# A change to a kernel

A Trainium2 kernel in raw Bass. Each change is traced through the code before it is run; then its result is given, and at the end why.

## The inputs

From the reference program:

~~~python
kernel_name = 'mk_adj_resnorm_d2_adj_r2_9cea06'
~~~

The reference program's inputs, by name, type and shape:

~~~text
x: float32 [4096, 128]
adj: float32 [4096, 4096]
L0_gnn_W1: float32 [128, 128]
L0_gnn_b1: float32 [128]
L0_gnn_W2: float32 [128, 128]
L0_gnn_b2: float32 [128]
L1_gnn_W1: float32 [128, 128]
L1_gnn_b1: float32 [128]
L1_gnn_W2: float32 [128, 128]
L1_gnn_b2: float32 [128]
~~~

## The kernel

This version passes the check below. Parts that the changes do not touch are left out, as marked.

~~~python
from contextlib import ExitStack
import concourse.bass as bass
from concourse import mybir
F32 = mybir.dt.float32
F32R = mybir.dt.float32r
BF16 = mybir.dt.bfloat16
U32 = mybir.dt.uint32
ALU = mybir.AluOpType
ACT = mybir.ActivationFunctionType
AX_X = mybir.AxisListType.X
P = 128
N = 4096
D = 128
NB = N // P
CW = 512
NC = N // CW
RB = CW // P
NU = 4
UB = NB // NU
UW = UB * CW
SB = 2
SUBS = NB // SB
SW = SB * CW
RING = 4
SPU = UB // SB
HB = 4
# ... lines 27 to 33 stand in the diff
EPS_NORM = 1e-5
EPS_DIST = 1e-10
SLOPE = 0.1
def chunks(eng, body, stages, first_stages, first_prev):
    body(0, 0, first_stages, first_prev)
    with eng.Fori(0, NC // 2 - 1) as k:
# ... lines 40 to 45 stand in the diff
            stage(prev, par)
def build(nc, x, adj, w1, b1, w2, b2, w3, b3, w4, b4, out):
    ctx = ExitStack()
    with ctx:
        def sb(name, shape, dt=F32):
            return ctx.enter_context(nc.sbuf_tensor(name, shape, dt))
        def sem(name):
            return ctx.enter_context(nc.semaphore(name))
        adjT = nc.dram_tensor("adjT", [NC, P, NB * CW], F32, kind="Internal").ap()
        scaled_rows = nc.dram_tensor("scaled_rows", [N, D], F32, kind="Internal").ap()
        stream = sb("stream", [P, NU, UW])
        high = sb("high", [P, RING, SW], F32R)
        low = sb("low", [P, RING, SW], F32R)
        op_hi = [sb(f"op_hi{i}", [P, N], F32R) for i in range(2)]
        op_lo = [sb(f"op_lo{i}", [P, N], F32R) for i in range(2)]
        xs = sb("xs", [P, NB, D])
        work = sb("work", [P, 2, HW])
        tmp_a = sb("tmp_a", [P, CW])
# ... lines 64 to 73 stand in the diff
        pick = sb("pick", [96, P], BF16)
        part = sb("part", [P, NU, NB])
        row_sum = sb("row_sum", [P, NB])
        root = sb("root", [P, NB])
        d_col = sb("d_col", [P, NB])
        sq_col = sb("sq_col", [P, NB])
        top_val = sb("top_val", [P, 2, TOP])
        top_idx = sb("top_idx", [P, 2, TOP], U32)
        near_val = sb("near_val", [P, NB, NK])
        near_idx = sb("near_idx", [P, NB, NK], U32)
        idx_now = sb("idx_now", [P, 2, 2, NK], U32)
        s_sum = sb("s_sum", [P, NB])
        stats = sb("stats", [P, RB, 6])
        moments = sb("moments", [P, RB, 2])
        std = sb("std", [P, RB])
        rstd = sb("rstd", [P, RB])
        eps_norm = sb("eps_norm", [P, 1])
        eps_dist = sb("eps_dist", [P, 1])
        ps = ctx.enter_context(nc.psum_tensor("ps", [P, 8, CW], F32))
# ... lines 93 to 98 stand in the diff
        op_lo_f = [t[:, :].bitcast(F32) for t in op_lo]
        high_f = high[:, :, :].bitcast(F32)
        consts_set = sem("consts_set")
        ident_zero = sem("ident_zero")
        passed = sem("passed")
        inputs_in = sem("inputs_in")
        unit_in = [sem(f"unit_in{q}") for q in range(NU)]
        turned = sem("turned")
        turned_out = sem("turned_out")
        turned_stored = [sem(f"turned_stored{i}") for i in range(2)]
        unit_summed = sem("unit_summed")
        sums_step = sem("sums_step")
        root_done = sem("root_done")
        scaled = sem("scaled")
        scaled_hi = sem("scaled_hi")
        scaled_lo = sem("scaled_lo")
        z_hi = sem("z_hi")
        z_lo = sem("z_lo")
        high_made = sem("high_made")
        low_made = sem("low_made")
# ... lines 119 to 130 stand in the diff
        sq_rest = sem("sq_rest")
        sq_second = sem("sq_second")
        sq_stored = sem("sq_stored")
        gram_l_made = sem("gram_l_made")
        gram_ready = sem("gram_ready")
        gram_out = sem("gram_out")
# ... lines 137 to 166 left out
        FREE = 2
        NORM = 3
        LOADS = 9
        block = ctx.enter_context(nc.Block())
        def bank(par):
            return ps[:, par, :]
        def fixed(eng):
            eng.sem_inc(passed, 1)
        def quarter(b, n=RB):
            return slice(b * n, b * n + n)
        @block.sync
        def _(sp):
# ... lines 179 to 186 stand in the diff
                sp.dma_start(stream[:, q, :].rearrange("p (r j) -> p r j", r=RB), src).then_inc(unit_in[q], 16)
            for q in range(NU):
# ... lines 189 to 219 stand in the diff
                        fixed(sp)
                        sp.wait_ge(low_made, SUBS * c + (SUBS * NC * k + SPU * (q - 3)))
                        fixed(sp)
                        load_turned(c, q)
# ... lines 224 to 242 stand in the diff
                    for s in range(SUBS):
                        run_stage(before, s, prev, 1 - par)
                        if isinstance(c, int) and c == 0:
                            operand_ready(s)
                        n = SUBS * NC * k + s + 1
                        pe.wait_ge(high_made, SUBS * c + n)
                        for m in range(SB):
                            jb = s * SB + m
                            cols = slice(jb * P, (jb + 1) * P)
                            a_hi = high[:, s % RING, m * CW:(m + 1) * CW]
                            mm(bank(par), op_hi[op][:, cols], a_hi, start=jb == 0, stop=False)
                            mm(bank(par), op_lo[op][:, cols], a_hi, start=False, stop=False)
                        pe.wait_ge(low_made, SUBS * c + n)
                        for m in range(SB):
                            jb = s * SB + m
                            last = mm(bank(par), op_hi[op][:, jb * P:(jb + 1) * P],
                                      low[:, s % RING, m * CW:(m + 1) * CW], start=False,
                                      stop=jb == NB - 1 and before_end is None)
                        last.then_inc(sub_used, 1)
                    if before_end is not None:
                        before_end(c, par)
                chunks(pe, body, stages, first_stages, NC - 1)
            def finish(stages):
                for s in sorted(stages):
                    run_stage(stages, s, NC - 1, 1)
            def by_quarter(sem, first):
                def wait(s):
                    if s % (SUBS // 4) == 0:
                        pe.wait_ge(sem, first + s // (SUBS // 4) + 1)
                return wait
            def by_chunk(sem):
                def wait(s):
# ... lines 275 to 295 stand in the diff
                for par in range(2):
                    pe.wait_ge(gram_l_made, 2 * k + (par + 1))
                    g_hi, g_lo = high[:, par, 0:P], high[:, par, P:2 * P]
                    for j in range(NC):
                        if j % (NC // 2) == 0:
                            pe.wait_ge(gram_out, 4 * k + (2 * par + j // (NC // 2) + 1))
                        cols = slice(j * CW, (j + 1) * CW)
                        mm(ps[:, j, :], g_hi, op_hi[1][:, cols], start=True, stop=False)
                        mm(ps[:, j, :], g_lo, op_hi[1][:, cols], start=False, stop=False)
                        mm(ps[:, j, :], g_hi, op_lo[1][:, cols], start=False, stop=False)
                        last = mm(ps[:, j, :], pick[:, :], sq_row[:, cols], start=False, stop=True)
                        if j % (NC // 2) == NC // 2 - 1:
                            last.then_inc(gram_ready, 1)
            pe.wait_ge(gram_out, 2 * NB + FREE)
            def add_neighbours(c, par):
# ... lines 311 to 314 left out
                last.then_inc(t_joined, 1)
            def linear2(b, par):
                pe.wait_ge(acc_taken, b + (NC + 1 + FREE))
                for r in range(RB):
                    last = mm(ps[:, 2, r * P:(r + 1) * P], tmp_a[:, r * P:(r + 1) * P], w_sb[:, 1, :],
                              start=True, stop=True)
                last.then_inc(out_lin, 1)
            def turn_x1(b, par):
                pe.wait_ge(x1_made, b + 1)
                for r in range(RB):
                    last = nc.tensor.transpose(ps[:, 3, r * P:(r + 1) * P], tmp_b[:, r * P:(r + 1) * P], ident[:, :])
                last.then_inc(x1_turned, 1)
            def linear3(b, par):
                pe.wait_ge(x1_turned_out, b + 1)
                for r in range(RB):
                    last = mm(ps[:, 4, r * P:(r + 1) * P], tmp_c[:, r * P:(r + 1) * P], w_sb[:, 2, :],
# ... lines 331 to 337 stand in the diff
                    last = mm(ps[:, 2, r * P:(r + 1) * P], tmp_a[:, r * P:(r + 1) * P], w_sb[:, 3, :],
                              start=True, stop=True)
                last.then_inc(v_ready, 1)
            stages2 = {2: [linear4]}
            a_pass(2, 1, by_chunk(feat_lo), stages2, stages1)
            def turn_h(b, par):
                pe.wait_ge(acc_taken, b + (3 * NC + 1 + FREE))
                for r in range(RB):
                    last = nc.tensor.transpose(ps[:, 3, r * P:(r + 1) * P], tmp_a[:, r * P:(r + 1) * P], ident[:, :])
                last.then_inc(h_turned, 1)
            stages3 = {2: [turn_h]}
            a_pass(3, 0, by_chunk(v_lo), stages3, stages2)
            finish(stages3)
# ... lines 351 to 378 stand in the diff
                        run_stage(before, s, prev, 1 - par)
# ... lines 380 to 426 stand in the diff
                for h in range(2):
                    act.wait_ge(gram_ready, 2 * QB * g + (2 * i + h + 1))
                    fixed(act)
                    act_fn(rows[:, par, h * HW:(h + 1) * HW].rearrange("p (m i) -> p m i", m=HB),
                           ps[:, h * HB:(h + 1) * HB, :], ACT.Relu, bias=sq_col[:, bass.ds(QB * g + i, 1)],
                           scale=-1.0).then_inc(gram_out, 1)
                act.wait_ge(gram_out, 2 * QB * g + (2 * i + 2 + FREE))
                act_fn(rows[:, par, HW:2 * HW], rows[:, par, HW:2 * HW], ACT.Copy, scale=-1.0).then_inc(row_second, 1)
            def quarter_s(g):
                vals = near_val[:, bass.ds(g * QB, QB), :]
                act.wait_ge(near_kept, QB * g + (QB + FREE))
                fixed(act)
                act_fn(vals, vals, ACT.Sqrt, bias=eps_dist[:, :], scale=-2.0).then_inc(s_made, 1)
                act.wait_ge(s_made, 3 * g + 1)
                fixed(act)
                act_fn(vals, vals, ACT.Exp, scale=-0.5).then_inc(s_made, 1)
# ... lines 443 to 462 left out
            def deviation(pass3):
                def stage(b, par):
                    act.wait_ge(var_ready, b + (NC * pass3 + 1))
                    act_fn(std[:, :], moments[:, :, 1], ACT.Sqrt, bias=eps_norm[:, :]).then_inc(std_ready, 1)
                return stage
# ... lines 468 to 472 left out
            def keep_x1_turned(b, par):
                act.wait_ge(x1_turned, b + 1)
                act_fn(tmp_c[:, :], ps[:, 3, :], ACT.Copy).then_inc(x1_turned_out, 1)
            def feat_high(b, par):
                act.wait_ge(feat_ready, b + 1)
                fixed(act)
                act_fn(op_hi[1][:, bass.ds(b * CW, CW)], ps[:, 4, :], ACT.Copy).then_inc(feat_hi, 1)
            stages1 = {4: [take_acc1], 10: [deviation(0)], 12: [keep_x1], 13: [keep_x1_turned], 15: [feat_high]}
            last_quarter = {4: [lambda b, par: quarter_s(3), lambda b, par: quarter_root(3),
                                lambda b, par: quarter_high(3)]}
            a_pass(1, stages1, last_quarter, None)
            def hidden(k, col):
                def stage(b, par):
                    act.wait_ge(sub_used, SUBS * b + SUBS * (NC * k + 1))
                    act_fn(tmp_a[:, :], bank(par), ACT.Relu, bias=b_col[:, col:col + 1]).then_inc(acc_taken, 1)
                return stage
            def v_high(b, par):
# ... lines 490 to 502 stand in the diff
        @block.vector
# ... lines 504 to 536 stand in the diff
                        run_stage(before, s, prev, 1 - par)
                        if s == SUBS:
                            break
                        dve.wait_ge(high_made, SUBS * c + (SUBS * NC * k + s + 1))
                        v.tensor_tensor(low[:, s % RING, :], stream[:, s // SPU, (s % SPU) * SW:(s % SPU + 1) * SW],
                                        high_f[:, s % RING, :], ALU.subtract).then_inc(low_made, 1)
                chunks(dve, body, stages, first_stages, first_prev)
# ... lines 544 to 579 stand in the diff
                fixed(dve)
                dve.wait_ge(row_first, QB * g + (i + 1))
                fixed(dve)
                dve.wait_ge(row_second, QB * g + (i + 1))
                fixed(dve)
                v.max(out=top_val[:, par, :], in_=rows[:, par, :]).then_inc(top_found, 1)
                dve.wait_ge(top_found, QB * g + (i + 1))
                fixed(dve)
                v.max_index(top_idx[:, par, :], top_val[:, par, :], rows[:, par, :]).then_inc(idx_found, 1)
            def quarter_sums(g):
                cols = bass.ds(g * QB, QB)
                dve.wait_ge(s_made, 3 * g + 2)
                v.tensor_reduce(out=s_sum[:, cols], in_=near_val[:, cols, :], axis=AX_X, op=ALU.add).then_inc(near_step, 1)
                dve.wait_ge(near_step, 3 * g + 1)
                v.tensor_tensor(row_sum[:, cols], row_sum[:, cols], s_sum[:, cols], ALU.add).then_inc(near_step, 1)
            def quarter_scale(g):
                cols = bass.ds(g * QB, QB)
                dve.wait_ge(s_made, 3 * g + 3)
                v.reciprocal(d_col[:, cols], root[:, cols]).then_inc(near_step, 1)
                dve.wait_ge(near_step, 3 * g + 3)
                if not (isinstance(g, int) and g == 0):
                    dve.wait_ge(scaled_stored, 16 * g)
                v.tensor_tensor(scaled_x.rearrange("p (b d) -> p b d", d=D), xs[:, cols, :],
# ... lines 603 to 609 stand in the diff
                    search(g, i)
                    if before is not None and i in (1, 3, 5):
                        {1: quarter_sums, 3: quarter_scale, 5: quarter_low}[i](before)
            search_quarter(0, None)
            search_quarter(1, 0)
            with dve.Fori(1, 3) as g:
                search_quarter(g + 1, g)
            def normalise(pass3, source, made):
                def step(b, i):
                    dve.wait_ge(norm_step, NORM * b + (NORM * NC * pass3 + i))
                def first(b, par):
# ... lines 621 to 624 left out
                    last.then_inc(norm_step, 1)
# ... lines 626 to 673 left out
        def _(pool):
# ... lines 675 to 705 left out
            pool.wait_ge(z_lo, NC)
            for par in range(2):
                gram_left(par, par)
            def add_b2(q):
                pool.wait_ge(scaled, q + 1)
                g.tensor_tensor(xs[:, q * QB:(q + 1) * QB, :], xs[:, q * QB:(q + 1) * QB, :],
                                b2_all[:, :].unsqueeze(1).to_broadcast([P, QB, D]), ALU.add).then_inc(biased, 1)
            for q in range(4):
# ... lines 714 to 716 left out
                with pool.Fori(QB // 2 * q + (q == 0), QB // 2 * (q + 1) - (q == 3)) as k:
                    for par in range(2):
                        gram_block(2 * k + par, par)
                if q:
                    add_b2(q - 1)
            for par in range(2):
# ... lines 723 to 729 stand in the diff
                fixed(pool)
                for r in range(2):
                    for m in range(NK):
                        g.indirect_dma_start(out=gath[:, s, r, m, :], out_offset=None, in_=scaled_rows,
                                             in_offset=bass.IndirectOffsetOnAxis(ap=idx_now[:, s, r, m:m + 1], axis=0)
                                             ).then_inc(gathered[s], 16)
            def combine(c, half, par):
                both = gath[:, half, :, :, :]
                pool.wait_ge(gathered[half], 16 * 2 * NK * (c + 1))
                g.tensor_tensor(both, both, near_val[:, bass.ds(c * RB + 2 * half, 2), :].unsqueeze(3)
                                .to_broadcast([P, 2, NK, D]), ALU.mult).then_inc(pool_step, 1)
                pool.wait_ge(pool_step, 4 * c + (2 * half + 1))
                g.tensor_tensor(both[:, :, 0:2, :], both[:, :, 0:2, :], both[:, :, 2:4, :], ALU.add).then_inc(pool_step, 1)
                pool.wait_ge(pool_step, 4 * c + (2 * half + 2))
                g.tensor_tensor(t_rows[:, par, 2 * half:2 * half + 2, :], both[:, :, 0, :], both[:, :, 1, :],
                                ALU.add).then_inc(t_made, 1)
# ... lines 746 to 761 left out
def kernel(**inputs):
# ... lines 763 to 767 left out
    for name in _INS:
        a = np.ascontiguousarray(inputs[name])
        arrays[f"in_{name}"] = a
        args.append(nc.dram_tensor(f"in_{name}", a.shape, mb.dt.from_np(a.dtype), kind="ExternalInput").ap())
    args.append(nc.dram_tensor("out_x", (N, D), F32, kind="ExternalOutput").ap())
# ... lines 773 to 775 left out
~~~

## The check

Each version is built for the chip and then run in the instruction-level simulator with its race detector on. The run must end, and the outputs must be finite and agree with the reference within bounds. A version can fail by a data race, a semaphore race, a deadlock, NaN or inf, wrong values, a read of memory that it has not written, or a refusal by the build. The simulator fills memory that was never written with NaN and refuses most reads of bytes that still belong to an earlier tile.

## Change 1, to the kernel above

~~~diff
--- before.py
+++ after.py
@@ -27,7 +27,23 @@
 HW = HB * CW
 QB = NB // 4
 QW = QB * P
-AHEAD = RING
+NGRP = 8
+SPG = SUBS // NGRP
+GW = SPG * SW
+LAG = 2
+EARLY = [SPG * c * (c - 1) // 2 for c in range(NC + 1)]
+REST_ORDER = [6, 7, 5, 4, 3, 2, 1, 0]
+REST_SUBS = [(o, c, s) for o, c in enumerate(REST_ORDER) for s in range(SPG * c, SUBS)]
+REST_LOADS = [(c, max(c, 2 * q), 2 * q + 2) for c in REST_ORDER for q in range(c // 2, NU)]
+REST_PER_SLOT = len(REST_LOADS) // NU
+REST_AT = [(u, i, i == 0) for u, (c, g0, g1) in enumerate(REST_LOADS) for i in range(SPG * (g1 - g0))]
+REST_SPLIT = [EARLY[NC] + sum(SPG * (g1 - g0) for _, g0, g1 in REST_LOADS[:u + 1]) for u in range(len(REST_LOADS))]
+REST_DONE = [EARLY[NC] + sum(SUBS - SPG * c for c in REST_ORDER[:o + 1]) for o in range(NC)]
+GAP = 6
+REST_START = []
+for _done in REST_DONE:
+    REST_START.append(max(_done - EARLY[NC], REST_START[-1] + GAP if REST_START else 0))
+REST_END = REST_START[-1] + SUBS + 1
 NK = 4
 TOP = 8
 PASSES = 4
@@ -40,6 +56,10 @@
         body(2 * k + 1, 1, stages, 2 * k)
         body(2 * k + 2, 0, stages, 2 * k + 1)
     body(NC - 1, 1, stages, NC - 2)
+def run_rest(steps, t):
+    for o, c in enumerate(REST_ORDER):
+        if t - REST_START[o] in steps:
+            steps[t - REST_START[o]](o, c)
 def run_stage(stages, s, prev, par):
     if stages and s in stages:
         for stage in stages[s]:
@@ -64,10 +84,11 @@
         tmp_b = sb("tmp_b", [P, CW])
         tmp_c = sb("tmp_c", [P, CW])
         w_sb = sb("w_sb", [P, 4, D])
-        b_col = sb("b_col", [P, 3])
+        b_col = sb("b_col", [P, 2])
+        b1_all = sb("b1_all", [P, D])
         b2_all = sb("b2_all", [P, D])
         ident = sb("ident", [P, P])
-        ones = sb("ones", [P, P])
+        ident_r = sb("ident_r", [P, P], F32R)
         neg_half = sb("neg_half", [P, P])
         half = sb("half", [P, 1])
         minus_one = sb("minus_one", [P, 1])
@@ -93,6 +114,7 @@
         rows = stream[:, 2:4, :]
         sq_row = work[0:96, 0, :].bitcast(BF16)
         scaled_x = work[:, 1, 0:QW]
+        rest = work[0:96, 1, QW:QW + CW]
         gath = work[:, 0, :].rearrange("p (s r k d) -> p s r k d", s=2, r=2, k=NK)
         t_rows = work[:, 1, 0:2 * RB * D].rearrange("p (s r d) -> p s r d", s=2, r=RB)
         op_hi_f = [t[:, :].bitcast(F32) for t in op_hi]
@@ -119,12 +141,12 @@
         sub_used = sem("sub_used")
         t_joined = sem("t_joined")
         acc_taken = sem("acc_taken")
-        diag_made = sem("diag_made")
-        drow_ready = sem("drow_ready")
-        drow_out = sem("drow_out")
+        part_hi = sem("part_hi")
+        part_lo = sem("part_lo")
         lin_ready = sem("lin_ready")
         lin_out = sem("lin_out")
         z_made = sem("z_made")
+        z_turned = sem("z_turned")
         squares_made = sem("squares_made")
         sq_ready = sem("sq_ready")
         sq_first = sem("sq_first")
@@ -179,8 +201,9 @@
             sp.dma_start(xs[:, :, :], x.rearrange("(b p) d -> p b d", p=P)).then_inc(inputs_in, 16)
             for i, w in enumerate((w1, w2, w3, w4)):
                 sp.dma_start(w_sb[:, i, :], w).then_inc(inputs_in, 16)
-            for i, b in enumerate((b1, b3, b4)):
+            for i, b in enumerate((b3, b4)):
                 sp.dma_start(b_col[:, i:i + 1], b.rearrange("(p a) -> p a", a=1)).then_inc(inputs_in, 16)
+            sp.dma_start(b1_all[:, :], b1.partition_broadcast(P)).then_inc(inputs_in, 16)
             sp.dma_start(b2_all[:, :], b2.partition_broadcast(P)).then_inc(inputs_in, 16)
             def load_rows(c, q):
                 src = adj[bass.ds(c * CW, CW), q * UB * P:(q + 1) * UB * P].rearrange("(r p) j -> p r j", p=P)
@@ -189,31 +212,34 @@
                 load_rows(0, q)
             with sp.Fori(1, NC) as c:
                 for q in range(NU):
-                    sp.wait_ge(turned, 8 * c + 2 * q - 6)
+                    sp.wait_ge(turned, SUBS * c + SPU * (q - 3))
                     fixed(sp)
                     sp.wait_ge(unit_summed, 4 * c + q - 3)
                     fixed(sp)
                     load_rows(c, q)
+            for u, (c, g0, g1) in enumerate(REST_LOADS):
+                slot = u % NU
+                if u < NU:
+                    sp.wait_ge(turned, SUBS * NC + SPU * (u - 3))
+                    sp.wait_ge(unit_summed, NU * (NC - 1) + u + 1)
+                else:
+                    sp.wait_ge(high_made, REST_SPLIT[u - NU])
+                    sp.wait_ge(low_made, REST_SPLIT[u - NU])
+                for i in range(2):
+                    sp.wait_ge(turned_stored[i], 16 * min(NU * (c + 1), NU * NC))
+                sp.dma_start(stream[:, slot, 0:(g1 - g0) * GW], adjT[c, :, g0 * GW:g1 * GW]).then_inc(unit_in[slot], 16)
             def load_turned(c, q):
                 sp.dma_start(stream[:, q, :], adjT[c, :, q * UW:(q + 1) * UW]).then_inc(unit_in[q], 16)
-            for i in range(2):
-                sp.wait_ge(turned_stored[i], 16 * NU)
-            for k in range(PASSES):
+            for k in range(1, PASSES):
                 for q in range(NU):
-                    if k == 0:
-                        sp.wait_ge(turned, 8 * NC - 6 + 2 * q)
-                        sp.wait_ge(unit_summed, 4 * NC - 3 + q)
-                    else:
-                        sp.wait_ge(high_made, SUBS * NC * k + SPU * (q - 3))
-                        sp.wait_ge(low_made, SUBS * NC * k + SPU * (q - 3))
+                    split = REST_SPLIT[q - NU] if k == 1 else SUBS * NC * k + SPU * (q - 3)
+                    sp.wait_ge(high_made, split)
+                    sp.wait_ge(low_made, split)
                     if k == 1 and q == 2:
                         sp.wait_ge(idx_found, NB + FREE)
                     if k == 1 and q == 3:
                         sp.wait_ge(scaled_stored, 16 * 4)
                     load_turned(0, q)
-                if k == 0:
-                    for i in range(2):
-                        sp.wait_ge(turned_stored[i], 16 * NC * NU)
                 with sp.Fori(1, NC) as c:
                     for q in range(NU):
                         sp.wait_ge(high_made, SUBS * c + (SUBS * NC * k + SPU * (q - 3)))
@@ -224,19 +250,40 @@
         @block.tensor
         def _(pe):
             mm = nc.tensor.matmul
+            def products(acc, op, first_block, m, start, stop):
+                pe.wait_ge(high_made, m + 1)
+                for i in range(SB):
+                    cols = slice((first_block + i) * P, (first_block + i + 1) * P)
+                    a_hi = high[:, m % RING, i * CW:(i + 1) * CW]
+                    mm(acc, op_hi[op][:, cols], a_hi, start=start and i == 0, stop=False)
+                    mm(acc, op_lo[op][:, cols], a_hi, start=False, stop=False)
+                pe.wait_ge(low_made, m + 1)
+                for i in range(SB):
+                    last = mm(acc, op_hi[op][:, (first_block + i) * P:(first_block + i + 1) * P],
+                              low[:, m % RING, i * CW:(i + 1) * CW], start=False, stop=stop and i == SB - 1)
+                last.then_inc(sub_used, 1)
             pe.wait_ge(consts_set, 2)
-            with pe.Fori(0, NC) as c:
-                for q in range(NU):
-                    pe.wait_ge(unit_in[q], 16 * c + 16)
-                    for h in range(2):
-                        pe.wait_ge(turned_out, 8 * c + (2 * q + h + 1))
-                        for m in range(HB):
-                            for r in range(RB):
-                                at = r * UB * P + (h * HB + m) * P
-                                last = nc.tensor.transpose(ps[:, HB * h + m, r * P:(r + 1) * P],
-                                                           stream[:, q, at:at + P], ident[:, :])
-                        last.then_inc(turned, 1)
-            pe.wait_ge(turned_out, 8 * NC + FREE)
+            for c in range(NC):
+                for s in range(SUBS):
+                    n = SUBS * c + s
+                    if s % SPU == 0:
+                        pe.wait_ge(unit_in[s // SPU], 16 * (c + 1))
+                    if n >= 3:
+                        pe.wait_ge(turned_out, n - 2)
+                    for i in range(SB):
+                        for r in range(RB):
+                            at = r * UB * P + (s % SPU * SB + i) * P
+                            last = nc.tensor.transpose(ps[:, 2 + n % 3 * SB + i, r * P:(r + 1) * P],
+                                                       stream[:, s // SPU, at:at + P], ident[:, :])
+                    last.then_inc(turned, 1)
+                    late = s - LAG
+                    if 0 <= late < SPG * c:
+                        if late == SPG * (c - 1):
+                            pe.wait_ge(scaled_lo, c)
+                        if late == 0 and c >= 3:
+                            pe.wait_ge(part_lo, c - 2)
+                        products(bank(c % 2), 0, late * SB, EARLY[c] + late, late == 0, late == SPG * c - 1)
+            pe.wait_ge(turned_out, SUBS * NC)
             def a_pass(k, op, operand_ready, stages, first_stages=None, before_end=None):
                 def body(c, par, before, prev):
                     pe.wait_ge(acc_taken, c + (NC * k + 1))
@@ -275,21 +322,48 @@
                     if s % (RB // SB) == 0:
                         pe.wait_ge(sem, s // (RB // SB) + 1)
                 return wait
-            def spread_d(b, par):
-                pe.wait_ge(diag_made, b + 1)
-                mm(ps[:, 2, :], ones[:, :], tmp_a[:, :], start=True, stop=True).then_inc(drow_ready, 1)
-            def linear1(b, par):
-                pe.wait_ge(acc_taken, b + (1 + FREE))
-                mm(ps[:, 3, :], w_sb[:, 0, :], tmp_a[:, :], start=True, stop=True).then_inc(lin_ready, 1)
-            def norms(b, par):
-                pe.wait_ge(squares_made, b + 1)
-                mm(ps[:, 4, :], neg_half[:, :], tmp_a[:, :], start=True, stop=True)
-                for r in range(RB):
-                    last = mm(ps[:, 5, r:r + 1], tmp_a[:, r * P:(r + 1) * P], half[:, :], start=True, stop=True)
+            def linear1(o, c):
+                pe.wait_ge(acc_taken, o + (1 + FREE))
+                if o:
+                    pe.wait_ge(z_made, o)
+                for r in range(RB):
+                    last = mm(ps[:, 2, r * P:(r + 1) * P], tmp_a[:, r * P:(r + 1) * P], w_sb[:, 0, :],
+                              start=True, stop=True)
+                last.then_inc(lin_ready, 1)
+            def turn_z(o, c):
+                if o:
+                    pe.wait_ge(squares_made, o)
+                    pe.wait_ge(z_lo, o)
+                pe.wait_ge(z_made, o + 1)
+                for r in range(RB):
+                    last = nc.tensor.transpose(ps[:, 3, r * P:(r + 1) * P], tmp_b[:, r * P:(r + 1) * P], ident[:, :])
+                last.then_inc(z_turned, 1)
+            def norms(o, c):
+                if o:
+                    pe.wait_ge(sq_rest, o)
+                pe.wait_ge(squares_made, o + 1)
+                mm(ps[:, 4, :], neg_half[:, :], tmp_c[:, :], start=True, stop=True)
+                for r in range(RB):
+                    last = mm(ps[:, 5, r:r + 1], tmp_c[:, r * P:(r + 1) * P], half[:, :], start=True, stop=True)
                 last.then_inc(sq_ready, 1)
-            stages0 = {0: [spread_d], 4: [linear1], 9: [norms]}
-            a_pass(0, 0, by_quarter(scaled_lo, 0), stages0)
-            finish(stages0)
+            for t in range(REST_END):
+                run_rest({2: linear1, 6: turn_z, 9: norms}, t)
+                if t < len(REST_SUBS):
+                    o, c, s = REST_SUBS[t]
+                    acc = bank(o % 2)
+                    if s == SPG * c:
+                        if o < 2:
+                            pe.wait_ge(part_lo, NC - 2 + o)
+                        else:
+                            pe.wait_ge(acc_taken, o - 1 + FREE)
+                        if c:
+                            rows_c = slice(c * CW, (c + 1) * CW)
+                            pe.wait_ge(part_lo, NC - 1)
+                            mm(acc, ident_r[:, :], op_hi[1][:, rows_c], start=True, stop=False)
+                            mm(acc, ident_r[:, :], op_lo[1][:, rows_c], start=False, stop=False)
+                    if t == 2:
+                        pe.wait_ge(scaled_lo, NC)
+                    products(acc, 0, s * SB, EARLY[NC] + t, c == 0 and s == 0, s == SUBS - 1)
             pe.wait_ge(z_lo, NC)
             pe.wait_ge(sq_stored, NC)
             with pe.Fori(0, NB // 2) as k:
@@ -331,7 +405,7 @@
                               start=True, stop=True)
                 last.then_inc(feat_ready, 1)
             stages1 = {2: [linear2], 9: [turn_x1], 11: [linear3]}
-            a_pass(1, 0, by_quarter(scaled_lo, 4), stages1, None, add_neighbours)
+            a_pass(1, 0, by_quarter(scaled_lo, NC), stages1, None, add_neighbours)
             def linear4(b, par):
                 pe.wait_ge(acc_taken, b + (2 * NC + 1 + FREE))
                 for r in range(RB):
@@ -351,28 +425,48 @@
         @block.scalar
         def _(act):
             act_fn = nc.scalar.activation
-            for freed in (turned_out, gram_out, acc_taken):
+            for freed in (gram_out, acc_taken):
                 act.sem_inc(freed, FREE)
-            def turn_unit(c, q):
-                for h in range(2):
-                    if not (isinstance(c, int) and c == 0 and q == 0):
-                        act.wait_ge(turned_stored[h], 64 * c + 16 * q)
-                    act.wait_ge(turned, 8 * c + (2 * q + h + 1))
-                    act_fn(work[:, h, :].rearrange("p (m i) -> p m i", m=HB),
-                           ps[:, h * HB:(h + 1) * HB, :], ACT.Copy).then_inc(turned_out, 1)
-                    act.wait_ge(turned_out, 8 * c + (2 * q + h + 1 + FREE))
-                    act.dma_start(adjT[c, :, q * UW + h * HW:q * UW + (h + 1) * HW], work[:, h, :]
-                                  ).then_inc(turned_stored[h], 16)
-            for q in range(NU):
-                turn_unit(0, q)
-            with act.Fori(1, NC - 1) as c:
-                for q in range(NU):
-                    turn_unit(c, q)
-            for q in range(NU):
-                if q == NU - 1:
-                    act.wait_ge(sums_step, 1)
-                    act_fn(root[:, :], row_sum[:, :], ACT.Sqrt).then_inc(root_done, 1)
-                turn_unit(NC - 1, q)
+            def dx_root(c):
+                act.wait_ge(sums_step, 2 * c + 1)
+                act_fn(root[:, c * RB:(c + 1) * RB], row_sum[:, c * RB:(c + 1) * RB], ACT.Sqrt).then_inc(root_done, 1)
+            def dx_high(c):
+                act.wait_ge(sums_step, 2 * c + 2)
+                for jb in range(c * RB, (c + 1) * RB):
+                    last = act_fn(op_hi[0][:, jb * P:(jb + 1) * P], xs[:, jb, :], ACT.Copy, scale=d_col[:, jb:jb + 1])
+                last.then_inc(scaled_hi, 1)
+            act.wait_ge(inputs_in, 16 * LOADS)
+            for c in range(NC):
+                for s in range(SUBS):
+                    n, grp = SUBS * c + s, s // SPG
+                    uses = (NGRP * c + grp) // 2
+                    if s % SPG == 0 and uses:
+                        act.wait_ge(turned_stored[grp % 2], 16 * uses)
+                        split = EARLY[c] + min(SPG * c, max(s - SPG, 0))
+                        if split:
+                            act.wait_ge(low_made, split)
+                    buf = work[:, grp % 2, s % SPG * SW:(s % SPG + 1) * SW]
+                    act.wait_ge(turned, n + 1)
+                    act_fn(buf.rearrange("p (m i) -> p m i", m=SB), ps[:, 2 + n % 3 * SB:2 + (n % 3 + 1) * SB, :],
+                           ACT.Copy).then_inc(turned_out, 1)
+                    act.wait_ge(turned_out, n + 1)
+                    if s % SPG == SPG - 1:
+                        act.dma_start(adjT[c, :, grp * GW:(grp + 1) * GW], work[:, grp % 2, :]
+                                      ).then_inc(turned_stored[grp % 2], 16)
+                    if grp < c:
+                        m = EARLY[c] + s
+                        if m >= RING:
+                            act.wait_ge(sub_used, m - RING + 1)
+                        act_fn(high[:, m % RING, :], buf, ACT.Copy).then_inc(high_made, 1)
+                    if c and s == 1:
+                        dx_root(c - 1)
+                    if c and s == 2:
+                        dx_high(c - 1)
+                if c:
+                    act.wait_ge(sub_used, EARLY[c + 1])
+                    act_fn(op_hi[1][:, c * CW:(c + 1) * CW], bank(c % 2), ACT.Copy).then_inc(part_hi, 1)
+            dx_root(NC - 1)
+            dx_high(NC - 1)
             def a_pass(k, stages, first_stages, first_prev):
                 def body(c, par, before, prev):
                     for s in range(SUBS + 1):
@@ -380,47 +474,43 @@
                         if s == SUBS:
                             break
                         if s % SPU == 0:
-                            act.wait_ge(unit_in[s // SPU], 16 * c + 16 * (NC * (k + 1) + 1))
-                        if not (k == 0 and isinstance(c, int) and c == 0 and s < RING):
-                            act.wait_ge(sub_used, SUBS * c + (SUBS * NC * k + s + 1 - RING))
+                            act.wait_ge(unit_in[s // SPU], 16 * c + 16 * (NC * k + REST_PER_SLOT + 1))
+                        act.wait_ge(sub_used, SUBS * c + (SUBS * NC * k + s + 1 - RING))
                         act_fn(high[:, s % RING, :], stream[:, s // SPU, (s % SPU) * SW:(s % SPU + 1) * SW],
                                ACT.Copy).then_inc(high_made, 1)
                 chunks(act, body, stages, first_stages, first_prev)
             def finish(stages):
                 for s in sorted(stages):
                     run_stage(stages, s, NC - 1, 1)
-            def dx_high(q):
-                for jb in range(q * QB, (q + 1) * QB):
-                    last = act_fn(op_hi[0][:, jb * P:(jb + 1) * P], xs[:, jb, :], ACT.Copy, scale=d_col[:, jb:jb + 1])
-                last.then_inc(scaled_hi, 1)
-            def keep_drow(b, par):
-                act.wait_ge(drow_ready, b + 1)
-                act_fn(tmp_b[:, :], ps[:, 2, :], ACT.Copy).then_inc(drow_out, 1)
-            def add_b1(b, par):
-                act.wait_ge(lin_ready, b + 1)
-                act_fn(tmp_b[:, :], ps[:, 3, :], ACT.Identity, bias=b_col[:, 0:1]).then_inc(lin_out, 1)
-            def squares(b, par):
-                act.wait_ge(z_made, b + 1)
-                fixed(act)
-                act_fn(tmp_a[:, :], tmp_c[:, :], ACT.Square).then_inc(squares_made, 1)
-                act_fn(op_hi[1][:, bass.ds(b * CW, CW)], tmp_c[:, :], ACT.Copy).then_inc(z_hi, 1)
-            def first_row(b, par):
-                act.wait_ge(turned_stored[0], 16 * NC * NU)
-                act.wait_ge(sq_ready, b + 1)
-                fixed(act)
-                act_fn(sq_row[:, bass.ds(b * CW, CW)], ps[0:96, 4, :], ACT.Copy).then_inc(sq_first, 1)
-            def second_row(b, par):
-                act.wait_ge(sq_rest, b + 1)
-                fixed(act)
-                act_fn(sq_row[32:64, bass.ds(b * CW, CW)], tmp_b[32:64, :], ACT.Copy)
-                act_fn(sq_row[64:96, bass.ds(b * CW, CW)], tmp_b[64:96, :], ACT.Copy).then_inc(sq_second, 1)
-            stages0 = {5: [keep_drow], 9: [add_b1], 11: [squares], 14: [first_row], 16: [second_row]}
-            act.wait_ge(inputs_in, 16 * LOADS)
-            act.wait_ge(sums_step, 2)
-            for q in range(4):
-                dx_high(q)
-            a_pass(0, stages0, None, None)
-            finish(stages0)
+            def take_acc0(o, c):
+                if o:
+                    act.wait_ge(lin_ready, o)
+                act.wait_ge(sub_used, REST_DONE[o])
+                act_fn(tmp_a[:, :], bank(o % 2), ACT.Copy).then_inc(acc_taken, 1)
+            def z_high(o, c):
+                act.wait_ge(z_turned, o + 1)
+                act_fn(op_hi[1][:, c * CW:(c + 1) * CW], ps[:, 3, :], ACT.Copy).then_inc(z_hi, 1)
+                if o:
+                    act.wait_ge(sq_ready, o)
+                act_fn(tmp_c[:, :], ps[:, 3, :], ACT.Square).then_inc(squares_made, 1)
+            def first_row(o, c):
+                act.wait_ge(turned_stored[0], 16 * NU * NC)
+                act.wait_ge(sq_ready, o + 1)
+                act_fn(sq_row[:, c * CW:(c + 1) * CW], ps[0:96, 4, :], ACT.Copy).then_inc(sq_first, 1)
+            def second_row(o, c):
+                act.wait_ge(sq_rest, o + 1)
+                act_fn(sq_row[32:64, c * CW:(c + 1) * CW], rest[32:64, :], ACT.Copy)
+                act_fn(sq_row[64:96, c * CW:(c + 1) * CW], rest[64:96, :], ACT.Copy).then_inc(sq_second, 1)
+            for t in range(REST_END):
+                run_rest({4: take_acc0, 10: z_high, 13: first_row, 15: second_row}, t)
+                if t < len(REST_SUBS):
+                    m = EARLY[NC] + t
+                    load, at, first = REST_AT[t]
+                    if first:
+                        act.wait_ge(unit_in[load % NU], 16 * (NC + load // NU + 1))
+                    act.wait_ge(sub_used, m - RING + 1)
+                    act_fn(high[:, t % RING, :], stream[:, load % NU, at * SW:(at + 1) * SW], ACT.Copy
+                           ).then_inc(high_made, 1)
             def gram_row(g, i):
                 par = i % 2
                 act.wait_ge(idx_found, QB * g + (i + 1))
@@ -490,13 +580,13 @@
                 act.wait_ge(v_ready, b + 1)
                 fixed(act)
                 act_fn(op_hi[0][:, bass.ds(b * CW, CW)], ps[:, 2, :], ACT.Copy).then_inc(v_hi, 1)
-            stages2 = {4: [hidden(2, 1)], 7: [v_high]}
+            stages2 = {4: [hidden(2, 0)], 7: [v_high]}
             a_pass(2, stages2, stages1, NC - 1)
             def store_y(b, par):
                 act.wait_ge(y_made, b + 1)
                 act.dma_start(out[bass.ds(b * CW, CW), :].rearrange("(r p) d -> p r d", p=P),
                               tmp_c[:, :].rearrange("p (r d) -> p r d", r=RB)).then_inc(y_stored, 16)
-            stages3 = {4: [hidden(3, 2)], 10: [deviation(1)], 13: [store_y]}
+            stages3 = {4: [hidden(3, 1)], 10: [deviation(1)], 13: [store_y]}
             a_pass(3, stages3, stages2, NC - 1)
             finish(stages3)
             act.wait_ge(y_stored, 16 * NC)
@@ -504,33 +594,51 @@
         def _(dve):
             v = nc.vector
             v.memset(half[:, :], 0.5)
-            v.memset(minus_one[:, :], -1.0)
             v.memset(eps_norm[:, :], EPS_NORM)
             v.memset(eps_dist[:, :], EPS_DIST)
             v.memset(neg_half[:, :], -0.5)
-            v.memset(ones[:, :], 1.0).then_inc(consts_set, 1)
+            v.memset(minus_one[:, :], -1.0)
+            dve.wait_ge(ident_zero, 2)
+            v.tensor_copy(ident_r[:, :], ident[:, :]).then_inc(consts_set, 1)
             for freed in (idx_found, near_kept):
                 dve.sem_inc(freed, FREE)
-            with dve.Fori(0, NC) as c:
-                for q in range(NU):
-                    dve.wait_ge(unit_in[q], 16 * c + 16)
-                    v.tensor_reduce(out=part[:, q, bass.ds(c * RB, RB)],
-                                    in_=stream[:, q, :].rearrange("p (r j) -> p r j", r=RB),
-                                    axis=AX_X, op=ALU.add).then_inc(unit_summed, 1)
-            dve.wait_ge(unit_summed, NC * NU)
-            v.tensor_reduce(out=row_sum[:, :], in_=part[:, :, :].rearrange("p q b -> p b q"),
-                            axis=AX_X, op=ALU.add).then_inc(sums_step, 1)
-            dve.wait_ge(root_done, 1)
-            v.reciprocal(d_col[:, :], root[:, :]).then_inc(sums_step, 1)
-            dve.wait_ge(sums_step, 2)
-            dve.wait_ge(inputs_in, 16 * LOADS)
-            for q in range(4):
-                dve.wait_ge(scaled_hi, q + 1)
-                for jb in range(q * QB, (q + 1) * QB):
+            def dx_reciprocal(c):
+                dve.wait_ge(root_done, c + 1)
+                v.reciprocal(d_col[:, c * RB:(c + 1) * RB], root[:, c * RB:(c + 1) * RB]).then_inc(sums_step, 1)
+            def dx_low(c):
+                dve.wait_ge(scaled_hi, c + 1)
+                for jb in range(c * RB, (c + 1) * RB):
                     cols = slice(jb * P, (jb + 1) * P)
                     last = v.scalar_tensor_tensor(out=op_lo[0][:, cols], in0=xs[:, jb, :], scalar=d_col[:, jb:jb + 1],
                                                   in1=op_hi_f[0][:, cols], op0=ALU.mult, op1=ALU.subtract)
                 last.then_inc(scaled_lo, 1)
+            dve.wait_ge(inputs_in, 16 * LOADS)
+            for c in range(NC):
+                for s in range(SUBS):
+                    if s % SPU == 0:
+                        dve.wait_ge(unit_in[s // SPU], 16 * (c + 1))
+                        v.tensor_reduce(out=part[:, s // SPU, c * RB:(c + 1) * RB],
+                                        in_=stream[:, s // SPU, :].rearrange("p (r j) -> p r j", r=RB),
+                                        axis=AX_X, op=ALU.add).then_inc(unit_summed, 1)
+                    if c and s == 1:
+                        dx_reciprocal(c - 1)
+                    if c and s == 3:
+                        dx_low(c - 1)
+                    grp, m = s // SPG, EARLY[c] + s
+                    if grp < c:
+                        dve.wait_ge(high_made, m + 1)
+                        v.tensor_tensor(low[:, m % RING, :], work[:, grp % 2, s % SPG * SW:(s % SPG + 1) * SW],
+                                        high_f[:, m % RING, :], ALU.subtract).then_inc(low_made, 1)
+                dve.wait_ge(unit_summed, NU * (c + 1))
+                v.tensor_reduce(out=row_sum[:, c * RB:(c + 1) * RB],
+                                in_=part[:, :, c * RB:(c + 1) * RB].rearrange("p q b -> p b q"),
+                                axis=AX_X, op=ALU.add).then_inc(sums_step, 1)
+                if c:
+                    cols = slice(c * CW, (c + 1) * CW)
+                    dve.wait_ge(part_hi, c)
+                    v.tensor_tensor(op_lo[1][:, cols], bank(c % 2), op_hi_f[1][:, cols], ALU.subtract).then_inc(part_lo, 1)
+            dx_reciprocal(NC - 1)
+            dx_low(NC - 1)
             def a_pass(k, stages, first_stages, first_prev):
                 def body(c, par, before, prev):
                     for s in range(SUBS + 1):
@@ -544,36 +652,42 @@
             def finish(stages):
                 for s in sorted(stages):
                     run_stage(stages, s, NC - 1, 1)
-            def diagonal(b, par):
-                for r in range(RB):
-                    last = v.tensor_scalar(tmp_a[:, r * P:(r + 1) * P], ident[:, :], d_col[:, bass.ds(b * RB + r, 1)],
-                                           None, ALU.mult)
-                last.then_inc(diag_made, 1)
-            def take_acc0(b, par):
-                dve.wait_ge(drow_out, b + 1)
-                dve.wait_ge(sub_used, SUBS * b + SUBS)
-                v.tensor_tensor(tmp_a[:, :], bank(par), tmp_b[:, :], ALU.mult).then_inc(acc_taken, 1)
-            def leaky(b, par):
-                dve.wait_ge(lin_out, b + 1)
-                v.scalar_tensor_tensor(out=tmp_c[:, :], in0=tmp_b[:, :], scalar=SLOPE,
-                                       in1=tmp_b[:, :], op0=ALU.mult, op1=ALU.max).then_inc(z_made, 1)
-            def z_low(b, par):
-                cols = bass.ds(b * CW, CW)
-                dve.wait_ge(z_hi, b + 1)
-                v.tensor_tensor(op_lo[1][:, cols], tmp_c[:, :], op_hi_f[1][:, cols], ALU.subtract).then_inc(z_lo, 1)
-            def rest_of_row(b, par):
-                dve.wait_ge(sq_first, b + 1)
-                v.tensor_tensor(tmp_b[0:96, :], ps[0:96, 4, :], sq_row[:, bass.ds(b * CW, CW)],
+            def leaky(o, c):
+                if o:
+                    dve.wait_ge(z_turned, o)
+                dve.wait_ge(lin_ready, o + 1)
+                for r in range(RB):
+                    last = v.scalar_tensor_tensor(out=tmp_b[:, r * P:(r + 1) * P], in0=ps[:, 2, r * P:(r + 1) * P],
+                                                  scalar=d_col[:, c * RB + r:c * RB + r + 1], in1=b1_all[:, :],
+                                                  op0=ALU.mult, op1=ALU.add)
+                last.then_inc(lin_out, 1)
+                dve.wait_ge(lin_out, o + 1)
+                v.scalar_tensor_tensor(out=tmp_b[:, :], in0=tmp_b[:, :], scalar=SLOPE, in1=tmp_b[:, :],
+                                       op0=ALU.mult, op1=ALU.max).then_inc(z_made, 1)
+            def z_low(o, c):
+                cols = slice(c * CW, (c + 1) * CW)
+                dve.wait_ge(z_hi, o + 1)
+                v.tensor_tensor(op_lo[1][:, cols], ps[:, 3, :], op_hi_f[1][:, cols], ALU.subtract).then_inc(z_lo, 1)
+            def rest_of_row(o, c):
+                dve.wait_ge(sq_first, o + 1)
+                if o:
+                    dve.wait_ge(sq_stored, o)
+                else:
+                    dve.wait_ge(turned_stored[1], 16 * NU * NC)
+                v.tensor_copy(sq_col[:, c * RB:(c + 1) * RB], ps[:, 5, 0:RB])
+                v.tensor_tensor(rest[:, :], ps[0:96, 4, :], sq_row[:, c * CW:(c + 1) * CW],
                                 ALU.subtract).then_inc(sq_rest, 1)
-                v.tensor_copy(sq_col[:, bass.ds(b * RB, RB)], ps[:, 5, 0:RB])
-            def third_row(b, par):
-                dve.wait_ge(sq_second, b + 1)
-                v.tensor_tensor(sq_row[64:96, bass.ds(b * CW, CW)], tmp_b[64:96, :],
-                                sq_row[64:96, bass.ds(b * CW, CW)], ALU.subtract).then_inc(sq_stored, 1)
-            stages0 = {1: [diagonal], 6: [take_acc0], 10: [leaky], 12: [z_low], 15: [rest_of_row], 16: [third_row]}
-            dve.wait_ge(ident_zero, 2)
-            a_pass(0, stages0, None, None)
-            finish(stages0)
+            def third_row(o, c):
+                dve.wait_ge(sq_second, o + 1)
+                v.tensor_tensor(sq_row[64:96, c * CW:(c + 1) * CW], rest[64:96, :],
+                                sq_row[64:96, c * CW:(c + 1) * CW], ALU.subtract).then_inc(sq_stored, 1)
+            for t in range(REST_END):
+                run_rest({7: leaky, 11: z_low, 14: rest_of_row, 16: third_row}, t)
+                if t < len(REST_SUBS):
+                    load, at, _ = REST_AT[t]
+                    dve.wait_ge(high_made, EARLY[NC] + t + 1)
+                    v.tensor_tensor(low[:, t % RING, :], stream[:, load % NU, at * SW:(at + 1) * SW],
+                                    high_f[:, t % RING, :], ALU.subtract).then_inc(low_made, 1)
             def search(g, i):
                 par = i % 2
                 dve.wait_ge(near_kept, QB * g + (i + 1))
@@ -603,7 +717,7 @@
                                 d_col[:, cols].unsqueeze(2).to_broadcast([P, QB, D]), ALU.mult).then_inc(scaled, 1)
             def quarter_low(g):
                 cols = bass.ds(g * QW, QW)
-                dve.wait_ge(scaled_hi, g + 5)
+                dve.wait_ge(scaled_hi, g + (NC + 1))
                 v.tensor_tensor(op_lo[0][:, cols], scaled_x, op_hi_f[0][:, cols], ALU.subtract).then_inc(scaled_lo, 1)
             def search_quarter(g, before):
                 for i in range(QB):
@@ -723,7 +837,7 @@
                 gram_block(NB - 2 + par, par, False)
             keep_nearest(NB - 1, 1)
             pool.wait_ge(scaled_stored, 16 * 4)
-            pool.wait_ge(scaled_lo, 8)
+            pool.wait_ge(scaled_lo, NC + 4)
             def gather_pair(n, s):
                 g.tensor_copy(idx_now[:, s, :, :], near_idx[:, bass.ds(2 * n, 2), :]).then_inc(idx_copied, 1)
                 pool.wait_ge(idx_copied, n + 1)
~~~

### Trace

1. Hunks in order.
- Constants: SPG=2, GW=2048, LAG=2, EARLY=[0,0,2,6,12,20,30,42,56], REST tables; `run_rest` added.
- SBUF: `b_col` [P,2], `b1_all`, `ident_r` (F32R) replaces `ones`; `rest` = work[0:96,1,1024:1536].
- Semaphores: `part_hi`, `part_lo`, `z_turned` replace three.
- SP: b1 broadcast; new `turned` count; REST_LOADS into `stream`; passes start at k=1.
- PE: transposes into banks 2..7, early products into banks 0/1, rest loop with `linear1`, `turn_z`, `norms` (banks 2, 3, 4, 5).
- ACT: evacuation to `work`, early `high`, dx per chunk, rest stages; `turned_out` loses FREE.
- DVE: per-chunk sums, early `low`, `part_lo`, rest stages.
- `scaled_hi`/`scaled_lo` offsets move from 4 to NC; `b_col` columns renumbered.

2. Tables. REST_SUBS has 128−56=72 entries, chunk lengths 4,2,6,8,10,12,14,16. REST_LOADS: 1+1+2+2+3+3+4+4=20, REST_PER_SLOT=5. REST_DONE=[60,62,68,76,86,98,112,128]; REST_START=[4,10,16,22,30,42,56,72]; REST_END=89. Totals of `high_made`, `low_made`, `sub_used` end at 128=SUBS·NC, as pass 1 expects. Input loads: 1+4+2+1+1=9=LOADS. `unit_in` before pass 1 is 16·13 per slot, and ACT waits 16·(8+5+1)=224 at k=1, c=0. EARLY[NC]=56 is a multiple of RING, so `t % RING` equals `m % RING`.

3. Early phase ordering. Is `work[:, grp%2]` overwritten too soon? ACT waits `turned_stored[grp % 2]` ≥ 16·uses and `low_made` ≥ split. At c=3, s=4 (grp 2), split=6+min(6,2)=8, covering DVE's reads m=6,7 of group 0; at s=0, split=EARLY[3]=6 covers the previous chunk. Banks: PE at n waits `turned_out` ≥ n−2, the evacuation of n−3, same bank pair. Slot q refill waits `turned` ≥ 16(c−1)+4(q+1) and `unit_summed`. These hold.

4. Cycle in the early phase? c=1: PE at s=2 waits `scaled_lo` ≥ 1. ACT: `dx_root(0)` at s=1, `dx_high(0)` at s=2 after evacuating n=18, which PE transposed before its wait. DVE: s=1 reciprocal, low(1) needs ACT high at s=1, issued before `dx_root`; s=3 `dx_low(0)` follows. c=7, s=4: ACT waits `sub_used` ≥ 43, PE's product late=0 issued at s=2. PE's last product late=13 at s=15 needs high(55) from ACT s=13, and PE's transpose at s=15 needs `turned_out` of s=12. No cycle.

5. Accumulator reuse. Early chunk c≥3 waits `part_lo` ≥ c−2; `part_lo` counts from c=1, so this is chunk c−2 in the same bank. DVE's bank read follows `part_hi`. Rest o=0 (c=6, bank 0) waits 6 and then 7; o=1 (bank 1) waits 7. o≥2 waits `acc_taken` ≥ o+1, meaning o−1 real takes, i.e. take of o−2. o=2 starts at t=6; ACT's `take_acc0(0)` stands at t=8 and needs `sub_used` ≥ 60, given after PE t=3; ACT highs t=6,7 need `sub_used` 59, 60. o=3 starts t=12, needs take(1) at ACT t=14; ACT highs t=12,13 need `sub_used` 65, 66 (PE t≤9); take(1) waits `lin_ready` ≥ 1, `linear1(0)` at PE t=6. Closed.

6. `scaled_lo` for t=0,1: blocks 24..27 belong to dx chunk 6, waited at c=7, late=12 (`scaled_lo` ≥ 7). t=2 uses blocks 28,29 and waits NC. Seeding by `ident_r` reads op_hi[1]/op_lo[1] chunk c, written under those names by the partial copies; `ident_r` is written as F32R by DVE before `consts_set`.

7. Rest loop cycles on PE. `linear1(0)` at t=6 waits take(0) at ACT t=8, whose predecessors are met (step 5). `turn_z(0)` at t=10 waits `leaky(0)` at DVE t=11; DVE low t=10 needs ACT high t=10, `sub_used` ≥ 63, PE t=6. `norms(0)` at t=13 waits `z_high(0)` at ACT t=14; high t=13 needs PE t=9; for o order at t=14, z_high(0) precedes take(1). `linear1(1)` at t=12 needs take(1) at ACT t=14, after z_high(0), which needs `turn_z(0)` at t=10: met. `leaky(1)` at DVE t=17 serves `turn_z(1)` at PE t=16; DVE low t=16 needs ACT high t=16, PE t=12. `norms(1)` at t=19 waits `sq_rest` 1, DVE t=18. SP: load u≥4 waits the split of load u−4, four loads behind. No deadlock found.

8. Bank 3 readers. `z_high`: first copy reads `ps[:, 3, :]` and increments `z_hi`; then a second instruction, `act_fn(tmp_c[:, :], ps[:, 3, :], ACT.Square)`, reads bank 3 again. `z_low` waits only `dve.wait_ge(z_hi, o + 1)` and then reads `ps[:, 3, :]`. Is DVE's read ordered against the Square? `z_hi` fires on the copy's completion, before or while the Square runs. Between `leaky(o)` and `z_low(o)` DVE waits only on `high_made`: for o=0, `z_high` is at ACT t=14, `z_low` at DVE t=15. DVE at t=14 executes low(14), waiting `high_made` ≥ 71, from ACT's high at t=14, issued after `z_high(0)` in that trip. The Trainium skill, page "PSUM — Partial Sum Buffer", states the ScalarE queue is strict FIFO and that an attached increment fires on completion; the high copy follows the Square on ACT. So for t<72 DVE's wait gives an order through ACT program order.

9. The last chunk. o=7: REST_START=72, `z_high(7)` at t=82, `z_low(7)` at t=83; no highs or lows exist for t≥72. DVE's preceding instructions: t=72 `third_row(6)`, t=79 `leaky(7)` (`z_turned` 7, `lin_ready` 8), then `z_low(7)` waiting `z_hi` ≥ 8 only. Nothing after the Square is waited. ACT's Square waits `sq_ready` ≥ 7, long met. So ACT reads bank 3 while DVE reads bank 3, all 128 partitions. The same skill page states that a ScalarE read with a VectorE read on one bank and quadrant is a collision with wrong data. In the earlier code both read `tmp_c` in SBUF, so this conflict is new. o=6 (t=66, 67) still has the indirect order.

10. Other shared banks and buffers. Bank 4: `first_row` then `rest_of_row` through `sq_first`. Bank 5 copy precedes the `sq_rest` instruction on DVE, and `norms(o)` waits `sq_rest` ≥ o. `first_row(o)` versus DVE: separate `sq_row` columns. `sq_row` overwrites work[.,0] after `turned_stored[0]` ≥ 512; DVE's early reads ended before the `sub_used` waits. `rest` waits `turned_stored[1]` or `sq_stored`. `tmp_a` is freed by `lin_ready`, `tmp_b` by `z_turned`, `tmp_c` by `sq_ready`. op_hi[1] chunk c is overwritten by `z_high` after its seeding, through `sub_used`. The transition to the gram phase depends on lines left out.

11. Values. Accumulator is [D, rows]; `linear1` yields rows×D, scaled by `d_col` per row, plus `b1_all`, leaky, transposed back to the old z layout. Early products cover blocks below 4c, the rest covers s≥2c. `leaky` takes one PSUM tensor input; legal.

12. Weighing. No deadlock, count error or value error appears. The one unordered pair is ACT's Square and DVE's `z_low` on PSUM bank 3, without any ordering line at o=7 on every schedule, and ordered only indirectly before. The forecast is a PSUM bank conflict reported as a race; the residual chance is a detector that tolerates two readers.

Verdict before the run: it fails with a data race (chance of passing: 22 in 100).

### Result

The version failed with a data race.

~~~text
PsumBankConflict: PSUM bank conflict (core 0): DVE READ(ps) and the earlier Activation READ(ps) both use PSUM bank 3, partitions 0-31, and nothing orders them: the earlier instruction is Activation instruction #412 and engine DVE is only synchronized with Activation instructions through #411.
Prior Instruction I-5889 : ACT Activation wait:S[sq_ready]>=7 out=[dt.float32@tmp_c_set:[[512, 128], [1, 512]]] in=[dt.float32@ps_set+1536:[[4096, 128], [1, 512]], 0, 1, 0] func=ActivationFunctionType.Square  update:S[squares_made]++1
Current Instruction I-7577 : DVE TensorTensor wait:S[z_hi]>=8 out=[dt.float32r@op_lo1_set:[[4096, 128], [1, 512]]] in=[dt.float32@ps_set+1536:[[4096, 128], [1, 512]], dt.float32@op_hi1_set:[[4096, 128], [1, 512]]] op=AluOpType.subtract  update:S[z_lo]++1
~~~

## Trying a fix

Step 9 of the trace found this fault: Activation #412, I-5889, is the Square of `z_high` at o=7 (`sq_ready` ≥ 7), and DVE I-7577 is `z_low`, whose `z_hi` ≥ 8 covers only #411, the copy. `z_low` must also wait for `squares_made`.

~~~diff
--- before.py
+++ after.py
@@ -668,4 +668,5 @@
                 cols = slice(c * CW, (c + 1) * CW)
                 dve.wait_ge(z_hi, o + 1)
+                dve.wait_ge(squares_made, o + 1)
                 v.tensor_tensor(op_lo[1][:, cols], ps[:, 3, :], op_hi_f[1][:, cols], ALU.subtract).then_inc(z_lo, 1)
             def rest_of_row(o, c):
~~~

The Square's own increment now precedes DVE's read of bank 3 for every o. The new wait adds an edge through `sq_ready` ≥ o to `norms(o-1)`, whose need, `rest_of_row(o-2)`, stands earlier in DVE's order because starts two chunks apart differ by at least 12 slots, so no cycle closes. No count or space changes. The remaining risk is a second fault in the rest phase or in the handover to the gram phase, where lines are left out. Chance of passing: 84 in 100.

The patched version passed the check.

The run confirms that the added wait removes the conflict and, in the simulator, closes no cycle; the patched version was not run on a chip. It cures the fault, since `squares_made` is incremented by the Square itself. `z_low` gives up its overlap with the Square. The message counts ACT's instructions in order ("through #411"), so in the simulator's account a wait on the Square covers the copy too, and the kept `z_hi` wait adds nothing there.

## Why change 1 failed

The rule that decides the case comes from the Trainium skill, page "PSUM — Partial Sum Buffer": two different engines that access one bank and quadrant at the same time collide, reads against reads included, raising an error and mostly returning wrong data. Before the change the ACT and DVE instructions both read `tmp_c` in SBUF, so no PSUM bank was shared. A chip would be harmed whenever the two reads overlap in time (not run).

The trace in hindsight. Steps 8 and 9 decided it: they named the two readers, showed the indirect order for t<72, and placed the failure at the last chunk. One clause of step 8 is too broad: for o=1 to 4, stages of chunk o−1 stand on DVE between `leaky(o)` and `z_low(o)` and wait on `sq_first` or `sq_second`, not only on `high_made`. Those ACT stages are issued before `z_high(o)`, so they do not order the Square, and the step's conclusion stands.

The result settles step 12's doubt: the detector rejects reads by two different engines on one bank and quadrant when nothing orders them. The patched version differs from the failing one only by one added wait, so the places closed in steps 3 to 7, 10 and 11 raised no failure in the simulator, nor did the transition to the gram phase, which step 10 left to omitted lines.

To carry over. When a change makes two engines access the same PSUM bank and quadrant, even only to read, check that something orders the two accesses, such as a wait on the first engine's last access there, or on a later compute instruction of that engine, and not only on an earlier one. Check the final trip separately, where waits that ordered the pair indirectly have ended.
